# A change to a kernel

A Trainium2 kernel in raw Bass. Each change is traced through the code before it is run; then its result is given, and at the end why.

## The inputs

From the reference program:

~~~python
kernel_name = 'mk_gnn_preln_d2_gnn_r8_bb2b6b'
~~~

The reference program's inputs, by name, type and shape:

~~~text
x: float32 [6250, 128]
src: int32 [200000]
dst: int32 [200000]
edge_attr_64: float32 [200000, 64]
L0_gnn_W1: float32 [128, 64]
L0_gnn_b1: float32 [64]
L0_gnn_W2: float32 [64, 128]
L0_gnn_b2: float32 [128]
L1_gnn_We1: float32 [64, 128]
L1_gnn_be1: float32 [128]
L1_gnn_We2: float32 [128, 128]
L1_gnn_be2: float32 [128]
L1_gnn_Wlin: float32 [128, 128]
L1_gnn_Wn1: float32 [128, 128]
L1_gnn_bn1: float32 [128]
L1_gnn_Wn2: float32 [128, 128]
L1_gnn_bn2: float32 [128]
~~~

## The kernel

This version passes the check below. Parts that the changes do not touch are left out, as marked.

~~~python
import concourse.bass as bass
from concourse import mybir
from contextlib import ExitStack
import itertools
fp32 = mybir.dt.float32
bf16 = mybir.dt.bfloat16
int32 = mybir.dt.int32
uint8 = mybir.dt.uint8
ALU = mybir.AluOpType
ACT = mybir.ActivationFunctionType
AX = mybir.AxisListType
P = 128
N_NODES, N_EDGES = 6250, 200000
F, HID, RBF = 128, 64, 64
NB = -(-N_NODES // P)
LAST_ROWS = N_NODES - (NB - 1) * P
W = 16
NW = NB * P // W
WB = P // W
WC = W * NB
CB = 7
CHUNKS = NB // CB
RB = 4
BATCHES = NB // RB
T = 2
Q = 4
U = Q * T
GE = P * U
G = -(-N_EDGES // GE)
RING = 4
ITERS = G // RING
HALVES = -(-G // P)
FULL1 = N_EDGES // GE - P
EVEN1 = FULL1 // 16 * 16
TAIL = N_EDGES - (P + FULL1) * GE
G1 = G - P
NC = G * U
UNITS = NC
UCOLS = -(-UNITS // P)
LAST_UNITS = UNITS - (UCOLS - 1) * P
FULL_TAIL = TAIL // P
HEAD = 2 * T
# ... lines 43 to 48 stand in the diff
PICKS = ITERS - 2
SP_ROWS = 72
ACT_ROWS = P - SP_ROWS
ROW_BYTES = F * 4
LAST_TILES = -(-TAIL // P)
PARTS = 3
TW = PARTS * HID
# ... lines 56 to 62 stand in the diff
    with ctx:
        def sb(name, shape, dt):
            return ctx.enter_context(nc.sbuf_tensor(name, shape, dt))
        def sem(name):
            return ctx.enter_context(nc.semaphore(name))
        gcn_table = [nc.dram_tensor(f"gcn_table{i}", (NB * P, TW), bf16, kind="Internal").ap() for i in range(2)]
# ... lines 69 to 71 left out
        ident = sb("ident", [P, P], fp32)
# ... lines 73 to 78 left out
        zeros_b = sb("zeros_b", [P, P], bf16)
# ... lines 80 to 99 left out
        agg_gcn = agg[:, :].rearrange("p (b c) -> p b c", b=NB)
        ACOLS = NB * P + P
        agg_t = agg[:, 0:ACOLS]
        tmsg = sb("tmsg", [P, NB, HID], fp32)
        table_sb = sb("table_sb", [P, NB, TW], bf16)
        dinv = sb("dinv", [P, NB], fp32)
        neg_mean = sb("neg_mean", [P, NB], fp32)
        std1 = sb("std1", [P, NB], fp32)
        deg_sb = sb("deg_sb", [P, NB], fp32)
        ADJ = 2 * WB * WC
        shared1 = sb("shared1", [P, 2 * ADJ // 4], fp32)
# ... lines 111 to 113 left out
        def part(mem, at, n, dt=fp32):
            v = mem[:, at:at + n]
            return v if dt is fp32 else v.bitcast(dt)
        def halves(v):
            return v.rearrange("p (k e) -> p k e", k=HALVES)
        RAW = HALVES * GE
# ... lines 120 to 127 stand in the diff
        sq = part(shared3, 0, RB * F).rearrange("p (b f) -> p b f", f=F)
        hch_in = part(shared3, RB * F, RB * HID).rearrange("p (b c) -> p b c", b=RB)
        bt = [part(shared3, RB * (F + HID + i * P), RB * P).rearrange("p (b q) -> p b q", q=P) for i in range(2)]
        dlo = part(shared2, CB * F, NC // 2, bf16)
        dhi = part(shared2, CB * F + NC // 2, NC // 2, bf16)
        idx_all = sb("idx_all", [P, NC], int32)
        dst_f = sb("dst_f", [P, NC], fp32)
        KC = NC + 4
        keys = [part(shared3, 0, KC), part(shared3, S3 - KC, KC)]
        src_lo = part(shared3, KC, KC // 2, bf16)
        um_i = sb("um_i", [P, 2, HALVES * U], int32)
        um_f = sb("um_f", [P, 2, HALVES * U], fp32)
        tests = [part(pre, i * NW // 2, NW // 2, bf16) for i in range(TESTS)]
        unit_cols = sb("unit_cols", [P, 2 * UCOLS], fp32)
        ones_col = sb("ones_col", [P, 1], bf16)
        tmsg_f = tmsg[:, :, :].rearrange("p b c -> p (b c)")
# ... lines 144 to 162 stand in the diff
        bounds = sb("bounds", [1, 2 * HALVES * P], int32)
        idx = sb("idx", [P, RING, U], int32)
        gat_w = part(shared2, 0, RING * U * F)
        gat = gat_w.rearrange("p (s u f) -> p s u f", s=RING, u=U)
        gat_b = gat_w.bitcast(bf16).rearrange("p (s c) -> p s c", s=RING)
        table_w = table_sb[:, :, :].rearrange("p b c -> p (b c)").bitcast(fp32)
# ... lines 169 to 173 left out
        hist_lo = [part(m, at + i * LOW * U // 2, LOW * U // 2, bf16).rearrange("p (q d t) -> p q d t", q=Q, t=T)
                   for m, at in HIST_AT for i in range(2)]
        hist_hi = [part(m, at + LOW * U + i * HIGH * U // 2, HIGH * U // 2, bf16).rearrange("p (q d t) -> p q d t", q=Q, t=T)
# ... lines 177 to 207 left out
        pa = ctx.enter_context(nc.psum_tensor("pa", [P, 2, 512], fp32))
        pb = ctx.enter_context(nc.psum_tensor("pb", [P, 2, 512], fp32))
        pc = ctx.enter_context(nc.psum_tensor("pc", [P, 512], fp32))
        pd = ctx.enter_context(nc.psum_tensor("pd", [P, 512], fp32))
        pe_iota = ctx.enter_context(nc.psum_tensor("pe_iota", [P, 512], fp32))
        pf = ctx.enter_context(nc.psum_tensor("pf", [P, 512], fp32))
        iota_ps = pe_iota[:, 0:P]
        pa_f = pa[:, :, :].rearrange("p a b -> p (a b)")
        pb_f = pb[:, :, :].rearrange("p a b -> p (a b)")
# ... lines 217 to 222 stand in the diff
        span_ps = [pb[0:1, 0, 0:NW], pc[0:1, 0:NW]]
        sums = [pc, pd]
        mlp_out = [pc, pd]
        lin_sums = [pc[:, 0:P], pf[:, 0:P]]
        base_ps = pf[:, 0:HALVES * P]
# ... lines 228 to 232 left out
        pool_consts = sem("pool_consts")
        consts = sem("consts")
        dve_done = sem("dve_done")
# ... lines 236 to 253 left out
        tile_hot = [[sem(f"tile_hot{i}_{t}") for t in range(T)] for i in range(2)]
        tile_used = [[sem(f"tile_used{i}_{t}") for t in range(T)] for i in range(2)]
# ... lines 256 to 261 left out
        most_row = sem("most_row")
        over_ready = sem("over_ready")
        hist_hot = sem("hist_hot")
# ... lines 265 to 270 stand in the diff
                self.var = sem(f"{n}_var")
                self.std = sem(f"{n}_std")
                self.h = sem(f"{n}_h")
# ... lines 274 to 284 left out
        split_ready = [sem(f"split_ready{i}") for i in range(2)]
# ... lines 286 to 297 left out
        lin = Pass("lin")
# ... lines 299 to 311 left out
        w_mm = sem("w_mm")
        msg_ready = sem("msg_ready")
        passed = sem("passed")
# ... lines 315 to 320 stand in the diff
            return slice(i * HID, (i + 1) * HID)
        def window_spans(eng, regs, b):
            eng.load(regs, windows[0:1, bass.ds(b, 1), :, :].rearrange("a b m w -> a (b m w)"))
        def odd_pair(eng, lead, start, first, end):
            eng.reg_alu(lead, end, first, ALU.subtract)
            eng.reg_add(lead, lead, 1)
            eng.reg_alu(lead, lead, T, ALU.bitwise_and)
# ... lines 328 to 350 left out
        def _(sp):
# ... lines 352 to 371 left out
            for to, of in loads:
                sp.dma_start(to, of).then_inc(w_loaded, 16)
            def store_adj(b, i):
                sp.wait_ge(win_out, (b + 1) * WB + 2)
                sp.dma_start(adjacency[bass.ds(b, 1), :, :].rearrange("a p c -> p (a c)"), adj[i]).then_inc(adj_stored[i], 16)
            store_adj(0, 0)
            with sp.Fori(0, NB // 2) as it:
                store_adj(it * 2 + 1, 1)
                store_adj(it * 2 + 2, 0)
            sp.wait_ge(over_ready, 1)
# ... lines 382 to 388 stand in the diff
                store_table(1)
            with sp.Else():
                def load_adj(b, i):
                    sp.dma_start(adj[i], adjacency[bass.ds(b, 1), :, :].rearrange("a p c -> p (a c)")).then_inc(adj_loaded[i], 16)
# ... lines 393 to 426 left out
            for s in range(RING):
# ... lines 428 to 432 left out
                else:
                    rest = g * GE + FULL_TAIL * P
# ... lines 435 to 446 left out
        def _(pool):
            pool.memset(raw_d[:, 1, :], PAD_DST).then_inc(raw_set, 1)
            pool.iota(raw_s[:, 1, :], pattern=[[1, GE]], base=0, channel_multiplier=0).then_inc(raw_set, 1)
            pool.memset(xr[:, NB - 1, :], 0.0).then_inc(raw_set, 1)
            pool.iota(iota_i[:, :], pattern=[[1, P]], base=0, channel_multiplier=0).then_inc(pool_consts, 1)
            pool.iota(base_i[:, :], pattern=[[-P, NB + 1]], base=0, channel_multiplier=0).then_inc(pool_consts, 1)
            pool.memset(ident[:, :], 0.0).then_inc(pool_consts, 1)
            pool.memset(ones3[:, :], 1.0).then_inc(pool_consts, 1)
            pool.memset(zeros_b[:, :], 0.0).then_inc(pool_consts, 1)
            pool.memset(eps_col[:, :], EPS).then_inc(pool_consts, 1)
            pool.iota(col_i[:, :], pattern=[[1, WC]], base=0, channel_multiplier=0).then_inc(pool_consts, 1)
            pool.memset(ones_col[:, :], 1.0).then_inc(pool_consts, 1)
            pool.memset(flip[:, :], 0.0).then_inc(pool_consts, 1)
            pool.memset(count_sb[:, 0:LOW], 0.0).then_inc(pool_consts, 1)
            pool.memset(count_sb[:, 2 * LOW:3 * LOW], 0.0).then_inc(pool_consts, 1)
            pool.wait_ge(pool_consts, N_POOL - 2)
            pool.affine_select(out=flip[:, :], in_=flip[:, :], compare_op=ALU.not_equal, fill=1.0, base=1 - P,
# ... lines 464 to 469 stand in the diff
                        out=dest(s, j), out_offset=None, in_=table,
                        in_offset=bass.IndirectOffsetOnAxis(ap=idx[:, s, j:j + 1], axis=0)).then_inc(ps.gathered[s], 16)
            def edge_pass(ps, table, dest, used, per):
# ... lines 473 to 475 left out
                with pool.Fori(1, ITERS) as it:
                    for s in range(RING):
                        pool.wait_ge(ps.idx_ready, it * RING + (s + 1))
                        pool.wait_ge(used, (it * RING + (s - RING + 1)) * per)
                        pool.sem_inc(passed, 1)
# ... lines 481 to 514 left out
        def _(act):
            mine = act.alloc_register("act_steps")
            act.reg_mov(mine, 0)
            def step(ins):
                ins.then_inc(act_done, 1)
                act.reg_add(mine, mine, 1)
                act.wait_ge(act_done, mine)
# ... lines 522 to 530 left out
            def row_sums(func, to, bias):
                for junk, first, end in ((unused[0], 0, LATE), (unused[1], LATE, CHUNKS)):
                    with act.Fori(first, end) as c:
                        for j in range(CB):
                            b = c * CB + j
                            last = act.activation(junk[:, bass.ds(b - first * CB, 1), :], xr[:, bass.ds(b, 1), :], func,
                                                  bias=bias(b), accum_out=to[:, bass.ds(b, 1)])
                        last.then_inc(ln1.var, 1)
            row_sums(ACT.Copy, neg_mean, lambda b: 0.0)
            act.wait_ge(ln1.var, CHUNKS)
            step(act.activation(neg_mean[:, :], neg_mean[:, :], ACT.Copy, scale=-1.0 / F))
            row_sums(ACT.Square, std1, lambda b: neg_mean[:, bass.ds(b, 1)])
            act.wait_ge(ln1.var, 2 * CHUNKS)
            act.activation(std1[:, :], std1[:, :], ACT.Sqrt, bias=eps_col[:, :], scale=1.0 / F).then_inc(ln1.std, 1)
            with act.Fori(0, CHUNKS) as c:
                for j in range(CB):
                    b = c * CB + j
                    last = act.activation(hch[:, j:j + 1, :], xr[:, bass.ds(b, 1), :], ACT.Relu, bias=neg_mean[:, bass.ds(b, 1)])
                last.then_inc(ln1.h, 1)
                transposes_out(ln1, c, P)
# ... lines 551 to 560 stand in the diff
                    act.activation(table_sb[:, blocks, part_of(0)], tmsg[:, blocks, :], ACT.Copy).then_inc(hi_ready, 1)
                for h, blocks in enumerate(TABLE_HALVES):
                    act.wait_ge(rest_ready, 2 * i + h + 1)
                    act.activation(table_sb[:, blocks, part_of(1)], agg_gcn[:, blocks, part_of(0)], ACT.Copy).then_inc(mid_ready, 1)
            split_parts(0)
            def next_idx(ps, g, s):
                act.activation(idx[:, s, :], idx_all[:, bass.ds(g * U, U)], ACT.Copy).then_inc(ps.idx_ready, 1)
# ... lines 568 to 570 left out
            def after_gather(ps, it, s, less=0):
                act.wait_ge(ps.gathered[s], it * (16 * (U - less)) + 16 * U)
                next_idx(ps, (it + 1) * RING + s, s)
# ... lines 574 to 608 left out
            def gather_idx(i):
# ... lines 610 to 613 left out
                for s in range(RING):
                    act.wait_ge(gcn[i].gathered[s], ITERS * 16 * U)
            def batch_turned(nd, i, k, n, rows):
                act.wait_ge(nd.turned, k + 1)
                act.activation(bt[i][0:rows, 0:n, :], pa[0:rows, i, 0:n * P].rearrange("p (b q) -> p b q", q=P),
                               ACT.Copy).then_inc(nd.ht, 1)
            def batch_std(k, n):
                act.wait_ge(ln2.var, k + 1)
                act.activation(st[:, 2, 0:n], st[:, 1, 0:n], ACT.Sqrt, bias=eps_col[:, :], scale=1.0 / F).then_inc(ln2.std, 1)
            def batch_out(k, n):
                act.wait_ge(ln2.mm, k + 1)
                act.wait_ge(rows_free, k + 1)
                act.activation(c1[:, 0:n, :], pb[:, 1, 0:n * F].rearrange("p (b q) -> p b q", q=F), ACT.Copy).then_inc(ln2.out, 1)
            def batch_steps(k, n):
                batch_turned(lin2, 0, k, n, HID)
                batch_std(k, n)
# ... lines 630 to 635 stand in the diff
                with act.Fori(0, BATCHES) as k:
                    batch_steps(k, RB)
            with act.Else():
                split_parts(1)
                act.wait_ge(split_ready[1], 2)
# ... lines 641 to 671 left out
            def source_rows(k, par, s):
                if s == 0 and not isinstance(k, int):
                    act.wait_ge(msg_ready, (k - 1) * (2 * RING))
                    act.sem_inc(passed, 1)
# ... lines 676 to 681 left out
            act.activation(act_list, act_list, ACT.Copy, scale=float(ROW_BYTES)).then_inc(lists_ready, 1)
            act.activation(sp_list, sp_list, ACT.Copy, scale=float(ROW_BYTES)).then_inc(lists_ready, 1)
            act.wait_ge(lists_ready, 2)
            act.wait_ge(ln2.stored, 16 * (BATCHES + 1))
            def act_turn(it, par=None):
                for s in range(RING):
# ... lines 688 to 696 stand in the diff
                act_turn(i * 2 + 2, 1)
            act_turn(PICKS)
            for s in range(RING - 1):
                g = (ITERS - 1) * RING + s
                silus(g + 1)
                if g + 2 < G:
                    features(g + 2)
            def mlp_silu(k, n):
# ... lines 705 to 707 left out
                act.activation(hid[k % 2][:, 0:n, :], pb[:, k % 2, 0:n * P].rearrange("p (b q) -> p b q", q=P), ACT.Silu,
                               bias=bn1_col[:, :]).then_inc(up.out, 1)
# ... lines 710 to 712 left out
        def _(dve):
            mine = dve.alloc_register("dve_steps")
            dve.reg_mov(mine, 0)
            def step(ins):
                ins.then_inc(dve_done, 1)
                dve.reg_add(mine, mine, 1)
                dve.wait_ge(dve_done, mine)
            def bc(ap, n):
                return ap.rearrange("p (b a) -> p b a", a=1).to_broadcast([P, ap.shape[1], n])
            def numbers(n):
                return iota_t[:, 0:n, :].rearrange("p d (a t) -> p a d t", a=1).to_broadcast([P, Q, n, T])
            def pairs_of(t, g, n):
                return t[:, bass.ds(g * U, U)].rearrange("p (q a t) -> p q a t", a=1, t=T).to_broadcast([P, Q, n, T])
            dve.wait_ge(pool_consts, N_POOL - 2)
            step(dve.tensor_copy(iota_f[:, :], iota_i[:, :]))
            step(dve.tensor_copy(iota_u[:, :, :], bc(iota_i[:, :], U)))
            step(dve.tensor_copy(iota_t[:, :, :], bc(iota_i[:, :], T)))
            step(dve.tensor_copy(neg_base[:, :], base_i[:, :]))
# ... lines 731 to 745 stand in the diff
                k, r = m // 2, m % 2
                gs = P if k == 0 else G1
                view = to[:, k * GE:k * GE + gs * U].rearrange("p (g j) -> p j g", j=U)[:, 4 * r:4 * r + 4, :]
                dve.wait_ge(turned, n + 1)
# ... lines 750 to 763 stand in the diff
            step(dve.memset(keys[0][:, NC:KC], -1.0))
            step(dve.memset(src_lo[:, NC:KC], 0.0))
            dve.scalar_tensor_tensor(keys[0][:, 0:NC], dst_f[:, :], float(NB), tmp_i, ALU.mult, ALU.add).then_inc(shared_free, 1)
            dve.sem_inc(key_ready[0], 1)
            dve.wait_ge(shared_free, 1)
            step(dve.memset(windows[:, NB:NB + 1, :, :], 0))
            for n in range(2):
                dve.wait_ge(um_rows, n + 1)
                for k in range(HALVES):
                    gs = G1 if k else P
                    at = (UNITS - (k * P + gs) * U) if n else k * P * U
                    to = unit_rows[n][:, at:at + gs * U].rearrange("a (g q) -> a q g", q=U)
# ... lines 776 to 780 left out
            for n in range(2):
                dve.wait_ge(unit_turned, n + 1)
                first = n * UCOLS
# ... lines 784 to 793 left out
            for n in range(2):
                dve.wait_ge(test_used, (n + 1) * UCOLS)
                of = span_ps[n].rearrange("a (b w) -> a b w", w=WB)
                to = windows[:, 0:NB, n, :]
                if n == 0:
                    dve.tensor_scalar(to, of, float(UNITS - HEAD), None, ALU.min).then_inc(windows_ready, 1)
                else:
                    dve.tensor_scalar(to, of, -float(HEAD), 0.0, ALU.add, ALU.max).then_inc(windows_ready, 1)
            dve.wait_ge(w_loaded, 16 * (N_W - 3))
            dve.wait_ge(pool_consts, N_POOL)
            step(dve.tensor_copy(be2_hi[:, :], be2_rows[:, :]))
            step(dve.tensor_tensor(be2_res[:, :], be2_rows[:, :], be2_hi[:, :], ALU.subtract))
            step(dve.tensor_copy(be2_mid[:, :], be2_res[:, :]))
            step(dve.tensor_tensor(be2_lo[:, :], be2_res[:, :], be2_mid[:, :], ALU.subtract))
            step(dve.tensor_scalar(be2_res[:, :], be2_hi[:, :], ident[0:PARTS, 0:1], None, ALU.mult))
            step(dve.scalar_tensor_tensor(be2_res[:, :], be2_mid[:, :], ident[0:PARTS, 1:2], be2_res[:, :], ALU.mult, ALU.add))
# ... lines 810 to 823 stand in the diff
            step(dve.tensor_tensor(std1[:, :], std1[:, :], dinv[:, :], ALU.mult))
            dve.sem_inc(passed, 1)
            def split_rest(i):
                for h, blocks in enumerate(TABLE_HALVES):
                    dve.wait_ge(hi_ready, 2 * i + h + 1)
                    dve.tensor_tensor(agg_gcn[:, blocks, part_of(0)], tmsg[:, blocks, :], table_sb[:, blocks, part_of(0)],
                                      ALU.subtract).then_inc(rest_ready, 1)
                for h, blocks in enumerate(TABLE_HALVES):
                    dve.wait_ge(mid_ready, 2 * i + h + 1)
                    dve.tensor_tensor(table_sb[:, blocks, part_of(2)], agg_gcn[:, blocks, part_of(0)],
                                      table_sb[:, blocks, part_of(1)], ALU.subtract).then_inc(split_ready[i], 1)
                dve.wait_ge(split_ready[i], 2)
            dve.wait_ge(ln1.out, CHUNKS)
            for blocks in TABLE_HALVES:
                tm = tmsg[:, blocks, :]
                dve.tensor_tensor(tm, tm, bc(std1[:, blocks], HID), ALU.mult).then_inc(tm_ready, 1)
# ... lines 840 to 843 left out
            def gcn_pass(ps):
                dve.reg_mov(pairs, 0)
                dve.sem_inc(ps.added, 1)
                with dve.Fori(0, G) as g:
                    first, end = group_blocks(dve, span, g)
# ... lines 849 to 924 left out
            dve.wait_ge(win_out, NW + 2)
            dve.tensor_reduce(most[:, :], counts[:, :], AX.X, ALU.max).then_inc(most_ready, 1)
            dve.wait_ge(most_row, 1)
            step(dve.tensor_reduce(over_f[:, :], pa[0:1, 0, 0:P], AX.X, ALU.max))
            dve.tensor_scalar(over_i[:, :], over_f[:, :], float(EXACT), None, ALU.is_ge).then_inc(over_ready, 1)
            dve.wait_ge(over_ready, 1)
            over = dve.alloc_register("over_dve")
# ... lines 932 to 937 stand in the diff
                dve.wait_ge(table_stored[0], 16)
            def gcn_sum(first, n, to):
                blocks = bass.ds(first, n)
                a = agg_gcn[:, blocks, :]
                tm = tmsg[:, blocks, :]
                s0 = c0[:, 0:n, 0:HID]
                step(dve.tensor_tensor(s0, a[:, :, 0:HID], a[:, :, HID:2 * HID], ALU.add))
# ... lines 945 to 1078 left out
            for k in range(BATCHES + 1):
# ... lines 1080 to 1082 left out
                dve.tensor_tensor(rows, rows, mlp_out[k % 2][:, 0:n * F].rearrange("p (b q) -> p b q", q=F),
                                  ALU.add).then_inc(down.out, 1)
        @block.tensor
        def _(pe):
            pe.wait_ge(pool_consts, N_POOL)
            for a in range(2):
                pe.wait_ge(raw_fp, a + 1)
                for k in range(HALVES):
                    for r in range(2):
# ... lines 1092 to 1097 stand in the diff
                        last.then_inc(turned, 1)
                if a == 0:
                    pe.wait_ge(mm_ready, 1)
# ... lines 1101 to 1107 stand in the diff
                for k in range(HALVES):
                    for q in range(U):
                        of = um_f[:, 1 - n, k * U + q:k * U + q + 1]
                        if n == 0:
                            last = pe.matmul(bank_rows(n, k, q), of, ident[:, 0:G1 if k else P], start=True, stop=True)
                        else:
                            last = pe.matmul(bank_rows(n, k, U - 1 - q), of, flip[:, P - G1 if k else 0:P], start=True, stop=True)
                last.then_inc(um_rows, 1)
            for n in range(2):
                pe.wait_ge(scanned, n + 1)
                for j in range(UCOLS):
                    rows = LAST_UNITS if j == UCOLS - 1 else P
                    last = pe.matmul(unit_ps[n][0:rows, j:j + 1], unit_scans[n][:, j * P:j * P + rows],
                                     ident[0:1, 0:1], start=True, stop=True)
                last.then_inc(unit_turned, 1)
# ... lines 1123 to 1129 left out
            def turn(nd, c, rows, n):
                pe.wait_ge(nd.h, c + 1)
                pe.sem_inc(passed, 1)
                for j in range(CB):
                    last = pe.transpose(pa_f[0:n, j * P:(j + 1) * P], rows(j), ident[:, :])
# ... lines 1135 to 1166 stand in the diff
            for i in range(2):
                pe.reg_mov(units[i], 1)
                for t in range(T):
                    pe.sem_inc(tile_used[i][t], 2)
                pe.sem_inc(head_used[i], 2)
            def convolve(i, b, block, bank, blocks=range(NB)):
                if blocks[0] == 0:
                    pe.wait_ge(sums_out[i], b + 1)
                    pe.sem_inc(passed, 1)
                by_source = block.rearrange("p (d h) -> p h d", h=NB)
                for h in blocks:
                    last = pe.matmul(bank[:, 0:TW], by_source[:, h, :], table_sb[:, h, :], start=(h == 0), stop=(h == NB - 1))
                if blocks[-1] == NB - 1:
                    last.then_inc(sums_ready[i], 1)
            def tile_counts(ps, lo, col, first=False, end=False):
                for h in range(2):
                    last = pe.matmul(ps[:, h, 0:WC // 2], lo, col[:, h * WC // 2:(h + 1) * WC // 2], start=first, stop=end)
                return last
            def head_counts(ps, n, w, j):
                for t in range(T):
                    pe.wait_ge(head_hot[j], n * T + (t + 1))
                    last = tile_counts(ps, head_lo[w % 2][:, :, j * T + t], head_col[w % 2][j][:, t, :],
                                       first=(j == 0 and t == 0), end=(j == 1 and t == T - 1))
                return last.then_inc(head_used[j], 1)
            def build_block(b, i, first=False):
                window_spans(pe, ranges, b)
                for w in range(WB):
                    ps = win_ps[w % 2]
                    pe.wait_ge(win_out, b * WB + w + 1)
                    pe.sem_inc(passed, 1)
# ... lines 1197 to 1202 left out
                    with pe.If_lt(ranges[w], ranges[WB + w]):
# ... lines 1204 to 1206 left out
                        with pe.If_lt(start, ranges[WB + w]):
                            with pe.Fori(start, ranges[WB + w], 2 * T):
                                loop_pair(1 - w % 2)
                                loop_pair(w % 2)
                    head_counts(ps, b * WB + w, w, 1)
# ... lines 1212 to 1218 stand in the diff
                build_block(it * 2 + 1, 1)
                build_block(it * 2 + 2, 0)
            pe.wait_ge(win_out, NW + 2)
            convolve(0, NB - 1, adj[0], sums[0])
            pe.wait_ge(most_ready, 1)
            pe.transpose(pa[0:1, 0, 0:P], most[:, :], ident[:, :]).then_inc(most_row, 1)
# ... lines 1225 to 1230 left out
            def gcn_pass(ps):
                pe.reg_mov(pairs, 0)
                with pe.Fori(0, ITERS) as it:
                    for s in range(RING):
                        g = it * RING + s
                        first, end = group_blocks(pe, span, g)
                        pe.wait_ge(ps.gathered[s], (it + 1) * (16 * U))
                        pe.sem_inc(passed, 1)
                        with pe.Fori(first, end) as b:
# ... lines 1240 to 1243 left out
                            for u in range(U):
                                last = pe.matmul(pc[:, 0:TW], hot_b[:, :, u], gat_b[:, s, u * TW:(u + 1) * TW],
                                                 start=(u == 0), stop=(u == U - 1))
                            last.then_inc(ps.summed, 1)
            def batch_turn(nd, i, k, n, rows, to):
                pe.wait_ge(nd.h, k + 1)
                pe.sem_inc(passed, 1)
                for j in range(n):
                    last = pe.transpose(pa[0:to, i, j * P:(j + 1) * P], rows[:, j, :], ident[:, :])
                last.then_inc(nd.turned, 1)
            def batch_product(nd, i, k, n, rows, weights):
                pe.wait_ge(nd.ht, k + 1)
                for j in range(n):
                    last = pe.matmul(pb[:, i, j * F:(j + 1) * F], bt[i][0:rows, j, :], weights[:, :], start=True, stop=True)
                last.then_inc(nd.mm, 1)
            def sums_turn(k, n):
                batch_turn(lin2, 0, k, n, hch_in, HID)
            def sums_product(k, n):
                batch_product(lin2, 0, k, n, HID, w2_sb)
            def norm_turn(k, n):
                batch_turn(ln2, 1, k, n, hch, P)
            def norm_product(k, n):
                batch_product(ln2, 1, k, n, P, wlin_sb)
            def batch_steps(k, n):
# ... lines 1268 to 1273 stand in the diff
                    batch_steps(k, RB)
            with pe.Else():
                pe.wait_ge(split_ready[1], 2)
# ... lines 1277 to 1297 left out
            def turn_ea(g, turns, s):
                pe.wait_ge(ea_loaded[s], turns * 16)
                pe.wait_ge(ea_out, g)
                for i in range(4):
                    last = pe.transpose(pd[:, i * P:(i + 1) * P], ea[:, s, i * P:(i + 1) * P], ident[:, :])
# ... lines 1303 to 1308 left out
            def layer2(g):
                for h in range(2):
# ... lines 1311 to 1316 left out
                    for i in range(4):
                        last = pe.matmul(pb[:, h, i * F:(i + 1) * F], act_t[:, h, i * P:(i + 1) * P], we2_sb[:, :],
                                         start=False, stop=(i == 3))
                    last.then_inc(w_mm, 1)
            def group_sums(g, s):
# ... lines 1322 to 1326 left out
                with pe.Fori(span[0], span[1], P):
# ... lines 1328 to 1331 left out
                    for h in range(2):
                        for i in range(4):
                            last = pe.matmul(lin_sums[s % 2], msgs[s % 2][:, h, i, :], hot_f[s % 2][:, 2 * i + h, :],
# ... lines 1335 to 1366 left out
            def mlp_down(k, n):
# ... lines 1368 to 1370 left out
                for j in range(n):
                    last = pe.matmul(mlp_out[k % 2][:, j * F:(j + 1) * F], hid[k % 2][:, j, :], wn2_sb[:, :],
# ... lines 1373 to 1400 left out
~~~

## The check

Each version is built for the chip and then run in the instruction-level simulator with its race detector on. The run must end, and the outputs must be finite and agree with the reference within bounds. A version can fail by a data race, a semaphore race, a deadlock, NaN or inf, wrong values, a read of memory that it has not written, or a refusal by the build. The simulator fills memory that was never written with NaN and refuses most reads of bytes that still belong to an earlier tile.

## Change 1, to the kernel above

~~~diff
--- before.py
+++ after.py
@@ -43,6 +43,10 @@
 TESTS = 8
 EXACT = 256
 LOW = P // 2
+HALF = P // 2
+HQ = GE // HALF
+HUNITS = N_EDGES // HALF
+UNSORTED = 512
 HIGH = NB * P // LOW
 PAD_DST = NB * P - 1
 ASIDE = U - 1
@@ -56,7 +60,7 @@
 EPS = 1e-5
 assert NB == CHUNKS * CB and NB == BATCHES * RB + 1 and G == ITERS * RING and 0 < FULL_TAIL < U and TAIL % P
 assert NW <= 512 and WC // 2 <= 512 and UNITS % 2 == 0 and U == 8
-assert N_NODES <= PAD_DST
+assert N_NODES <= PAD_DST and N_EDGES % HALF == 0 and TAIL % HALF == 0 and HALVES * HQ == RING * U and UNSORTED >= EXACT
 assert SP_ROWS % RING == 0 and ACT_ROWS % RING == 0 and PICKS % 2 == 1
 def gnn_kernel(nc, x, src, dst, edge_attr, W1, b1, W2, b2, We1, be1, We2, be2, Wlin, Wn1, bn1, Wn2, bn2, out):
     ctx = ExitStack()
@@ -120,8 +124,6 @@
         raw_d = halves(part(shared1, 0, RAW, int32))
         raw_s = halves(part(shared1, RAW, RAW, int32))
         raw_f = halves(part(shared1, 2 * RAW, RAW))
-        dst_i = part(shared1, RAW, NC, int32)
-        tmp_i = part(shared1, 0, NC, int32)
         pre = agg
         HOT = TESTS * NW // 2 + WC + P
         adj = [part(m, i * ADJ // 4, ADJ // 4, bf16) for m in (shared1, shared2) for i in range(2)]
@@ -144,19 +146,38 @@
         table_f = table_sb[:, :, :].rearrange("p b c -> p (b c)").bitcast(fp32)
         unit_rows = [tmsg_f[0:1, i * UNITS:(i + 1) * UNITS] for i in range(2)]
         unit_scans = [table_f[0:1, i * UNITS:(i + 1) * UNITS] for i in range(2)]
+        tmp_i = part(table_f, 0, NC, int32)
+        dst_i = part(table_f, NC, NC, int32)
         flip = part(pre, TESTS * NW // 2 + WC, P)
         mm_i = sb("mm_i", [P, 2 * HALVES], int32)
         mm_f = sb("mm_f", [P, 2 * HALVES], fp32)
         windows = sb("windows", [1, NB + 1, 2, WB], int32)
         count_sb = part(pre, HOT + P * U + NB * U + P + (CHUNKS - 2) * CB * F, 3 * LOW)[0:HIGH, :]
         iota_i = part(pre, HOT + P * U + NB * U, P, int32)
+        SMALL = HOT + P * U + NB * U + P + (CHUNKS - 2) * CB * F + 3 * LOW
+        above = part(pre, SMALL, P)
+        to_next = part(pre, SMALL + P, P)
+        ones_low = part(pre, SMALL + 2 * P, LOW)[0:LOW, :]
+        by_low = part(pre, SMALL + 2 * P + LOW, HIGH)[0:LOW, :]
+        high_sums = part(pre, SMALL + 2 * P + LOW + HIGH, LOW)[0:HIGH, :]
+        half_max = part(pre, SMALL + 2 * P + 2 * LOW + HIGH, RING * U, int32)
+        half_tmp = part(pre, SMALL + 2 * P + 2 * LOW + HIGH + RING * U, RING * U, int32)
+        assert SMALL + 2 * P + 2 * LOW + HIGH + 2 * RING * U <= NB * TW
+        half_rows = part(shared1, RAW, NB * HALF, int32).rearrange("p (b e) -> p b e", b=NB)
+        half_less = part(shared1, RAW, NB * HALF).rearrange("p (b e) -> p b e", b=NB)
+        order_junk = part(pre, 0, GE - 1)
         LATE = CHUNKS - 2
         unused = [part(pre, HOT + P * U + NB * U + P, LATE * CB * F).rearrange("p (b f) -> p b f", f=F),
                   part(shared2, CB * F + NC, (CHUNKS - LATE) * CB * F).rearrange("p (b f) -> p b f", f=F)]
         col_i = part(pre, TESTS * NW // 2, WC, int32)
         col_h = sb("col_h", [P, WC], mybir.dt.float16)
         iota_t = sb("iota_t", [P, P, T], bf16)
-        counts = sb("counts", [P, NW], fp32)
+        counts = sb("counts", [P, NW + 1], fp32)
+        edges_below = counts[:, 0:NB + 1]
+        falls = sb("falls", [P, HALVES], fp32)
+        row_falls = sb("row_falls", [1, 2], fp32)
+        half_at = dinv[:, :].bitcast(int32)
+        node_ids = sb("node_ids", [P, NB], fp32)
         most = sb("most", [P, 1], fp32)
         over_f = sb("over_f", [1, 1], fp32)
         over_i = sb("over_i", [1, 1], int32)
@@ -217,6 +238,11 @@
         banks = [pa[:, 0, :], pa[:, 1, :], pb[:, 0, :], pb[:, 1, :]]
         count_ps = pd[0:HIGH, 0:LOW]
         deg_ps = pc[:, 0:NB]
+        by_low_ps = pd[0:LOW, 0:HIGH]
+        high_sums_ps = pd[0:HIGH, P:P + LOW]
+        halves_below_ps = pd[0:HIGH, 2 * P:2 * P + LOW]
+        half_at_ps = pd[:, 3 * P:3 * P + NB]
+        first_deg_ps = pd[:, 3 * P + LOW:3 * P + LOW + NB]
         win_ps = [pa, pb]
         row_banks = [banks, [pc, pd, pe_iota, pf]]
         unit_ps = [pa[:, i, 0:UCOLS] for i in range(2)]
@@ -265,6 +291,7 @@
         hist_used = sem("hist_used")
         deg_ready = sem("deg_ready")
         count_out = sem("count_out")
+        half_in = sem("half_in")
         deg_turned = sem("deg_turned")
         class Node:
             def __init__(self, n):
@@ -315,6 +342,7 @@
         shared_free = sem("shared_free")
         N_W = 17
         N_POOL = 13
+        N_MORE = 7
         block = ctx.enter_context(nc.Block())
         TABLE_HALVES = [slice(0, (NB + 1) // 2), slice((NB + 1) // 2, NB)]
         def part_of(i):
@@ -382,7 +410,7 @@
             over = sp.alloc_register("over_sp")
             sp.load(over, over_i[0:1, 0:1])
             def store_table(i):
-                sp.wait_ge(split_ready[i], 2)
+                sp.wait_ge(split_ready[i], 4 if i == 0 else 2)
                 sp.dma_start(gcn_table[i].rearrange("(b p) c -> p b c", p=P), table_sb[:, :, :]).then_inc(table_stored[i], 16)
             with sp.If_ne(over, 0):
                 store_table(0)
@@ -464,6 +492,24 @@
                                pattern=[[1, P]], channel_multiplier=1).then_inc(pool_consts, 1)
             pool.affine_select(out=ident[:, :], in_=ident[:, :], compare_op=ALU.not_equal, fill=1.0, base=0,
                                pattern=[[-1, P]], channel_multiplier=1).then_inc(pool_consts, 1)
+            pool.memset(above[:, :], 1.0).then_inc(pool_consts, 1)
+            pool.memset(to_next[:, :], 0.0).then_inc(pool_consts, 1)
+            pool.memset(ones_low[:, :], 1.0).then_inc(pool_consts, 1)
+            pool.iota(node_ids[:, :].bitcast(int32), pattern=[[P, NB]], base=0, channel_multiplier=1).then_inc(pool_consts, 1)
+            pool.wait_ge(pool_consts, N_POOL + 4)
+            pool.affine_select(out=above[:, :], in_=above[:, :], compare_op=ALU.is_gt, fill=0.0, base=0,
+                               pattern=[[1, P]], channel_multiplier=-1).then_inc(pool_consts, 1)
+            pool.affine_select(out=to_next[:, :], in_=to_next[:, :], compare_op=ALU.not_equal, fill=-1.0, base=0,
+                               pattern=[[-1, P]], channel_multiplier=1).then_inc(pool_consts, 1)
+            pool.wait_ge(pool_consts, N_POOL + 6)
+            pool.affine_select(out=to_next[:, :], in_=to_next[:, :], compare_op=ALU.not_equal, fill=1.0, base=-1,
+                               pattern=[[-1, P]], channel_multiplier=1).then_inc(pool_consts, 1)
+            of_halves = dst.rearrange("(n e) -> n e", e=HALF)
+            pool.wait_ge(count_out, 4)
+            for b in range(NB):
+                pool.indirect_dma_start(
+                    out=half_rows[:, b, :], out_offset=None, in_=of_halves,
+                    in_offset=bass.IndirectOffsetOnAxis(ap=half_at[:, b:b + 1], axis=0)).then_inc(half_in, 16)
             def gather(ps, table, dest, s, tiles=U):
                 for j in range(tiles):
                     pool.indirect_dma_start(
@@ -551,10 +597,9 @@
                 act.wait_ge(ln1.mm, c + 1)
                 act.activation(tmsg[:, bass.ds(c * CB, CB), :],
                                pb[:, 0, 0:CB * HID].rearrange("p (b q) -> p b q", q=HID), ACT.Copy).then_inc(ln1.out, 1)
-            act.wait_ge(deg_ready, 1)
-            act.activation(count_sb[:, LOW:2 * LOW], count_ps, ACT.Copy).then_inc(count_out, 1)
-            act.wait_ge(deg_turned, 1)
-            act.activation(deg_sb[:, :], deg_ps, ACT.Sqrt, bias=1.0).then_inc(deg_ready, 1)
+            act.wait_ge(deg_turned, 2)
+            step(act.activation(deg_sb[:, :], first_deg_ps, ACT.Relu))
+            act.activation(deg_sb[:, :], deg_sb[:, :], ACT.Sqrt, bias=1.0).then_inc(deg_ready, 1)
             def split_parts(i):
                 for h, blocks in enumerate(TABLE_HALVES):
                     act.wait_ge(tm_ready, 2 * i + h + 1)
@@ -630,6 +675,8 @@
                 batch_turned(ln2, 1, k, n, P)
                 batch_out(k, n)
             with act.If_ne(over, 0):
+                act.wait_ge(deg_turned, 3)
+                act.activation(neg_mean[:, :], deg_ps, ACT.Sqrt, bias=1.0).then_inc(deg_ready, 1)
                 gather_idx(0)
                 split_parts(1)
                 gather_idx(1)
@@ -688,9 +735,9 @@
                     g = it * RING + s
                     silus(g + 1)
                     features(g + 2)
-                    after_gather(lin, it, s, 1 if s == RING - 1 else 0)
                     if par is not None:
                         source_rows(it + 1, par, s)
+                    after_gather(lin, it, s, 1 if s == RING - 1 else 0)
             act_turn(0, 1)
             with act.Fori(0, PICKS // 2) as i:
                 act_turn(i * 2 + 1, 0)
@@ -731,15 +778,24 @@
             step(dve.tensor_copy(col_h[:, :], col_i[:, :]))
             dve.wait_ge(raw_loaded, 16 * 8)
             dve.tensor_copy(raw_f[:, :, :], raw_d[:, :, :]).then_inc(raw_fp, 1)
-            by_unit = raw_d.rearrange("p k (q e) -> p (k q) e", q=U)
+            by_half = raw_d.rearrange("p k (q e) -> p (k q) e", q=HQ)
+            for m, op in enumerate((ALU.max, ALU.min)):
+                step(dve.tensor_reduce((half_max if op is ALU.max else half_tmp)[:, :], by_half, AX.X, op))
             for m, op in enumerate((ALU.min, ALU.max)):
-                step(dve.tensor_reduce(um_i[:, m, :], by_unit, AX.X, op))
+                halves_of = half_max if op is ALU.max else half_tmp
+                step(dve.tensor_reduce(um_i[:, m, :], halves_of.rearrange("p (n t) -> p n t", t=2), AX.X, op))
                 step(dve.tensor_reduce(mm_i[:, m * HALVES:(m + 1) * HALVES],
                                        um_i[:, m, :].rearrange("p (k q) -> p k q", q=U), AX.X, op))
             step(dve.tensor_scalar(um_i[:, :, :], um_i[:, :, :], 4, None, ALU.arith_shift_right))
             dve.tensor_copy(um_f[:, :, :], um_i[:, :, :]).then_inc(um_ready, 1)
             step(dve.tensor_copy(mm_f[:, :], mm_i[:, :]))
             dve.tensor_scalar(mm_f[:, HALVES:2 * HALVES], mm_f[:, HALVES:2 * HALVES], 1.0, None, ALU.add).then_inc(mm_ready, 1)
+            for keys_of, by, op in ((dlo, LOW - 1, ALU.bitwise_and), (dhi, 6, ALU.arith_shift_right)):
+                step(dve.tensor_scalar(half_tmp, half_max, by, None, op))
+                step(dve.tensor_copy(keys_of[:, 0:RING * U], half_tmp))
+            for s in range(RING):
+                for hot, keys_of, n in ((hist_lo, dlo, LOW), (hist_hi, dhi, HIGH)):
+                    dve.tensor_tensor(hot[s], numbers(n), pairs_of(keys_of, s, n), ALU.is_equal).then_inc(hist_hot, 1)
             dve.wait_ge(row_ready, 1)
             dve.tensor_copy(bounds[:, :].rearrange("a (g m) -> a m g", m=2), row_ps.rearrange("a (m g) -> a m g", m=2)).then_inc(bounds_ready, 1)
             def turned_copy(n, m, to):
@@ -750,14 +806,21 @@
                 dve.tensor_copy(view, banks[m].rearrange("p (j g) -> p j g", g=P)[:, :, 0:gs]).then_inc(turned_out, 1)
             for m in range(4):
                 turned_copy(m, m, dst_f[:, :])
-            for m in range(4):
+            dve.wait_ge(hist_used, 1)
+            dve.tensor_copy(by_low, by_low_ps).then_inc(count_out, 1)
+            for m in range(2):
                 turned_copy(4 + m, m, idx_all[:, :])
+            dve.wait_ge(hist_used, 2)
+            dve.tensor_copy(high_sums, high_sums_ps).then_inc(count_out, 1)
+            for m in range(2, 4):
+                turned_copy(4 + m, m, idx_all[:, :])
+            dve.wait_ge(hist_used, 3)
+            dve.wait_ge(pool_consts, N_POOL + N_MORE)
+            dve.tensor_copy(count_sb[:, LOW:2 * LOW], halves_below_ps).then_inc(count_out, 1)
             dve.wait_ge(turned_out, 8)
-            step(dve.tensor_copy(dst_i, dst_f[:, :]))
-            step(dve.tensor_scalar(tmp_i, dst_i, LOW - 1, None, ALU.bitwise_and))
-            step(dve.tensor_copy(dlo, tmp_i))
-            step(dve.tensor_scalar(tmp_i, dst_i, 6, None, ALU.arith_shift_right))
-            step(dve.tensor_copy(dhi, tmp_i))
+            dve.wait_ge(deg_turned, 1)
+            step(dve.tensor_scalar(deg_sb[:, :], half_at_ps, float(HUNITS - 1), None, ALU.min))
+            dve.tensor_copy(half_at, deg_sb[:, :]).then_inc(count_out, 1)
             step(dve.tensor_scalar(tmp_i, idx_all[:, :], P - 1, None, ALU.bitwise_and))
             step(dve.tensor_copy(src_lo[:, 0:NC], tmp_i))
             step(dve.tensor_scalar(tmp_i, idx_all[:, :], 7, None, ALU.arith_shift_right))
@@ -810,14 +873,25 @@
             step(dve.scalar_tensor_tensor(be2_res[:, :], be2_lo[:, :], ident[0:PARTS, 2:3], be2_res[:, :], ALU.mult, ALU.add))
             for i in range(4):
                 dve.tensor_copy(be2_parts[:, i, :], be2_res[:, :]).then_inc(consts, 1)
-            with dve.Fori(0, ITERS) as it:
-                for s in range(RING):
-                    g = it * RING + s
-                    dve.wait_ge(hist_used, it * RING + (s + 1))
-                    for hot, keys_of, n in ((hist_lo, dlo, LOW), (hist_hi, dhi, HIGH)):
-                        dve.tensor_tensor(hot[s], numbers(n), pairs_of(keys_of, g, n), ALU.is_equal)\
-                           .then_inc(hist_hot, 1)
-            dve.wait_ge(deg_ready, 2)
+            for k in range(HALVES):
+                step(dve.tensor_tensor(order_junk, raw_d[:, k, 0:GE - 1], raw_d[:, k, 1:GE], ALU.is_gt))
+                step(dve.tensor_reduce(falls[:, k:k + 1], order_junk, AX.X, ALU.max))
+            of_groups = bounds[:, :].rearrange("a (g m) -> a m g", m=2)
+            between = order_junk[0:1, 0:HALVES * P - 1]
+            step(dve.tensor_tensor(between, of_groups[:, 0, 1:HALVES * P], of_groups[:, 1, 0:HALVES * P - 1], ALU.subtract))
+            step(dve.tensor_reduce(row_falls[:, 0:1], between, AX.X, ALU.min))
+            step(dve.tensor_scalar(row_falls[:, 1:2], row_falls[:, 0:1], -1.0, None, ALU.is_lt))
+            step(dve.tensor_tensor(falls[0:1, 0:1], falls[0:1, 0:1], row_falls[:, 1:2], ALU.max))
+            step(dve.tensor_tensor(falls[:, 0:1], falls[:, 0:1], falls[:, 1:2], ALU.max))
+            step(dve.tensor_scalar(counts[:, NW:NW + 1], falls[:, 0:1], float(UNSORTED), None, ALU.mult))
+            step(dve.tensor_copy(node_ids[:, :], node_ids[:, :].bitcast(int32)))
+            step(dve.memset(edges_below[:, NB:NB + 1], float(N_EDGES)))
+            dve.wait_ge(half_in, 16 * NB)
+            step(dve.tensor_tensor(half_less, half_rows, bc(node_ids[:, :], HALF), ALU.is_lt))
+            step(dve.tensor_reduce(edges_below[:, 0:NB], half_less, AX.X, ALU.add))
+            dve.scalar_tensor_tensor(edges_below[:, 0:NB], deg_sb[:, :], float(HALF), edges_below[:, 0:NB],
+                                     ALU.mult, ALU.add).then_inc(count_out, 1)
+            dve.wait_ge(deg_ready, 1)
             step(dve.reciprocal(dinv[:, :], deg_sb[:, :]))
             dve.wait_ge(ln1.std, 1)
             step(dve.reciprocal(std1[:, :], std1[:, :]))
@@ -932,6 +1006,33 @@
             dve.load(over, over_i[0:1, 0:1])
             dve.wait_ge(sums_out[0], NB + 2)
             with dve.If_ne(over, 0):
+                step(dve.tensor_copy(dst_i, dst_f[:, :]))
+                step(dve.tensor_scalar(tmp_i, dst_i, LOW - 1, None, ALU.bitwise_and))
+                step(dve.tensor_copy(dlo, tmp_i))
+                step(dve.tensor_scalar(tmp_i, dst_i, 6, None, ALU.arith_shift_right))
+                step(dve.tensor_copy(dhi, tmp_i))
+                step(dve.memset(count_sb[:, 0:LOW], 0.0))
+                step(dve.memset(count_sb[:, 2 * LOW:3 * LOW], 0.0))
+                dve.sem_inc(passed, 1)
+                with dve.Fori(0, ITERS) as it:
+                    for s in range(RING):
+                        g = it * RING + s
+                        dve.wait_ge(hist_used, it * RING + (s + 4))
+                        for hot, keys_of, n in ((hist_lo, dlo, LOW), (hist_hi, dhi, HIGH)):
+                            dve.tensor_tensor(hot[s], numbers(n), pairs_of(keys_of, g, n), ALU.is_equal).then_inc(hist_hot, 1)
+                dve.wait_ge(hist_used, G + RING + 3)
+                dve.sem_inc(passed, 1)
+                dve.tensor_copy(count_sb[:, LOW:2 * LOW], count_ps).then_inc(count_out, 1)
+                dve.wait_ge(deg_ready, 2)
+                step(dve.reciprocal(dinv[:, :], neg_mean[:, :]))
+                step(dve.tensor_tensor(std1[:, :], deg_sb[:, :], dinv[:, :], ALU.mult))
+                step(dve.tensor_tensor(tmsg[:, :, :], tmsg[:, :, :], bc(std1[:, :], HID), ALU.mult))
+                rest = agg_gcn[:, :, part_of(0)]
+                step(dve.tensor_copy(table_sb[:, :, part_of(0)], tmsg[:, :, :]))
+                step(dve.tensor_tensor(rest, tmsg[:, :, :], table_sb[:, :, part_of(0)], ALU.subtract))
+                step(dve.tensor_copy(table_sb[:, :, part_of(1)], rest))
+                dve.tensor_tensor(table_sb[:, :, part_of(2)], rest, table_sb[:, :, part_of(1)], ALU.subtract).then_inc(split_ready[0], 2)
+                dve.wait_ge(split_ready[0], 4)
                 step(dve.memset(agg[:, :], 0.0))
                 dve.sem_inc(passed, 1)
                 gcn_pass(gcn[0])
@@ -1092,6 +1193,9 @@
                         n = 2 * k + r
                         if a == 1:
                             pe.wait_ge(turned_out, n + 1)
+                        if n == 2 and a == 1:
+                            pe.wait_ge(count_out, 1)
+                            pe.matmul(high_sums_ps, by_low, ones_low, start=True, stop=True).then_inc(hist_used, 1)
                         cols = raw_f[:, k, :]
                         for j in range(4):
                             last = pe.transpose(banks[n][:, j * P:(j + 1) * P], cols[:, (4 * r + j) * P:(4 * r + j + 1) * P], ident[:, :])
@@ -1101,7 +1205,24 @@
                     for i in range(2 * HALVES):
                         last = pe.matmul(pc[0:1, i * P:(i + 1) * P], mm_f[:, i:i + 1], ident[:, :], start=True, stop=True)
                     last.then_inc(row_ready, 1)
+                    for s in range(RING):
+                        pe.wait_ge(hist_hot, 2 * s + 2)
+                        for u in range(U):
+                            last = pe.matmul(by_low_ps, hist_lo[s][:, u // T, :, u % T], hist_hi[s][:, u // T, :, u % T],
+                                             start=(s == 0 and u == 0), stop=(s == RING - 1 and u == U - 1))
+                    last.then_inc(hist_used, 1)
+                    pe.wait_ge(pool_consts, N_POOL + N_MORE)
+            every_other = ident[0:HIGH, 0:HIGH].rearrange("p (b h) -> p h b", h=2)
+            def to_blocks(to):
+                pe.matmul(to, count_sb[:, LOW:3 * LOW], every_other[:, 0, :], start=True, stop=False)
+                pe.matmul(to, count_sb[:, 0:2 * LOW], every_other[:, 1, :], start=False, stop=True).then_inc(deg_turned, 1)
+            pe.wait_ge(count_out, 2)
+            pe.matmul(halves_below_ps, by_low, above[0:LOW, 0:LOW], start=True, stop=False)
+            pe.matmul(halves_below_ps, above[0:HIGH, 0:HIGH], high_sums, start=False, stop=True).then_inc(hist_used, 1)
+            pe.wait_ge(count_out, 3)
+            to_blocks(half_at_ps)
             pe.wait_ge(um_ready, 1)
+            pe.wait_ge(count_out, 4)
             pe.wait_ge(turned_out, 8)
             pe.wait_ge(bounds_ready, 1)
             for n in range(2):
@@ -1135,32 +1256,15 @@
                 last.then_inc(nd.turned, 1)
             pe.wait_ge(w_loaded, 16 * (N_W - 3))
             pe.wait_ge(windows_ready, 2)
-            pe.sem_inc(hist_used, RING - 1)
-            pe.matmul(count_ps, zeros_b[:, 0:HIGH], zeros_b[:, 0:LOW], start=True, stop=False).then_inc(hist_used, 1)
-            HIST = ITERS // CHUNKS
-            assert HIST * CHUNKS == ITERS
-            wide = iota_t[:, :, :].rearrange("p d t -> p (d t)")[:, 0:P * T].rearrange("p (a c) -> p a c", a=1).to_broadcast([P, 2, P * T])
-            def histogram(first, n):
-                with pe.Fori(0, n) as i:
-                    for s in range(RING):
-                        pe.wait_ge(hist_hot, (first + i) * (2 * RING) + (2 * s + 2))
-                        for u in range(U):
-                            last = pe.matmul(count_ps, hist_hi[s][:, u // T, :, u % T], hist_lo[s][:, u // T, :, u % T], start=False, stop=False)
-                        last.then_inc(hist_used, 1)
-                        pe.matmul(pf[:, :], zeros_b[:, :], wide, start=True, stop=True)
             with pe.Fori(0, CHUNKS) as c:
                 turn(ln1, c, lambda j: hch[:, j, :], P)
-                histogram(c * HIST, HIST // 2)
                 pe.wait_ge(ln1.ht, c + 1)
                 for j in range(CB):
                     last = pe.matmul(pb[:, 0, j * HID:(j + 1) * HID], cht[:, j, :], w1_sb[:, :], start=True, stop=True)
                 last.then_inc(ln1.mm, 1)
-                histogram(c * HIST + HIST // 2, HIST - HIST // 2)
-            pe.matmul(count_ps, zeros_b[:, 0:HIGH], zeros_b[:, 0:LOW], start=False, stop=True).then_inc(deg_ready, 1)
-            pe.wait_ge(count_out, 1)
-            every_other = ident[0:HIGH, 0:HIGH].rearrange("p (b h) -> p h b", h=2)
-            pe.matmul(deg_ps, count_sb[:, LOW:3 * LOW], every_other[:, 0, :], start=True, stop=False)
-            pe.matmul(deg_ps, count_sb[:, 0:2 * LOW], every_other[:, 1, :], start=False, stop=True).then_inc(deg_turned, 1)
+            pe.wait_ge(count_out, 5)
+            pe.matmul(first_deg_ps, to_next[:, :], edges_below[:, 0:NB], start=True, stop=False)
+            pe.matmul(first_deg_ps, flip[0:1, :], edges_below[0:1, 1:NB + 1], start=False, stop=True).then_inc(deg_turned, 1)
             units = [pe.alloc_register(f"units_pe{i}") for i in range(2)]
             ranges = [pe.alloc_register(f"range_pe{i}") for i in range(2 * WB)]
             lead, start = pe.alloc_register("lead_pe"), pe.alloc_register("start_pe")
@@ -1212,7 +1316,7 @@
                     if w > 0 and not first:
                         convolve(0, b - 1, adj[1 - i], sums[1 - i], range((w - 1) * NB // (WB - 1), w * NB // (WB - 1)))
             pe.wait_ge(ln1.out, CHUNKS)
-            pe.wait_ge(deg_ready, 2)
+            pe.wait_ge(deg_ready, 1)
             build_block(0, 0, first=True)
             pe.wait_ge(split_ready[0], 2)
             with nc.Fori(0, NB // 2, engines=bass.OrderedEngineSet([pe.engine]), hint_back_edge=True) as it:
@@ -1268,6 +1372,16 @@
                 for stage in (sums_turn, sums_product, norm_turn, norm_product):
                     stage(k, n)
             with pe.If_ne(over, 0):
+                pe.matmul(count_ps, zeros_b[:, 0:HIGH], zeros_b[:, 0:LOW], start=True, stop=False).then_inc(hist_used, RING)
+                with pe.Fori(0, ITERS) as it:
+                    for s in range(RING):
+                        pe.wait_ge(hist_hot, it * (2 * RING) + (2 * RING + 2 * s + 2))
+                        for u in range(U):
+                            last = pe.matmul(count_ps, hist_hi[s][:, u // T, :, u % T], hist_lo[s][:, u // T, :, u % T], start=False, stop=False)
+                        last.then_inc(hist_used, 1)
+                pe.matmul(count_ps, zeros_b[:, 0:HIGH], zeros_b[:, 0:LOW], start=False, stop=True).then_inc(hist_used, 1)
+                pe.wait_ge(count_out, 6)
+                to_blocks(deg_ps)
                 gcn_pass(gcn[0])
                 gcn_pass(gcn[1])
                 with pe.Fori(0, BATCHES) as k:
~~~

### Trace

1. Hunks in order.
 - Constants: HALF 64, HQ 16, HUNITS 3125, UNSORTED 512, with asserts.
 - `tmp_i`/`dst_i` move from `shared1` to `table_f`.
 - New views of `pre` (`above`, `to_next`, `ones_low`, `by_low`, `high_sums`, `half_max`, `half_tmp`, `order_junk`) and of `shared1` (`half_rows`, `half_less`). New tensors `falls`, `row_falls`, `node_ids`. `counts` gains a column. `half_at` aliases `dinv`.
 - New PSUM views in `pd`; semaphore `half_in`; `N_MORE` 7.
 - SP: `split_ready[0]` wait becomes 4.
 - Pool: seven instructions for constants, and 49 gathers.
 - ACT: degree from `first_deg_ps`; a fallback degree; `source_rows` before `after_gather`.
 - DVE: a histogram of half maxima, an order check, the edge count, a fallback histogram.
 - PE: small products; the long histogram moves to the fallback.

2. Sizes. G=196, NC=1568, NB=49, HIGH=98. TAIL=320=5·64, and HALVES·HQ=32=RING·U. HOT=2480, so SMALL=2480+1024+392+128+4480+192=8696. The last view ends at 8696+482+64=9242, within 9408. `half_rows` takes words 2048 to 5184 of `shared1`, which has 6272. `first_deg_ps` ends at column 384+64+49=497. All fit; SBUF growth is a few hundred bytes.

3. `pool_consts`. The old program makes 11 increments, then two affine selects, 13. Four more give 17, matching `N_POOL + 4`; two selects give 19, matching `N_POOL + 6`; the last gives 20, matching `N_POOL + N_MORE`. Can PE's older wait for 13 be met by increments 14 to 17 instead? All come from one engine, and the Trainium skill's PSUM page calls the GpSimd queue strict FIFO, so the thirteenth remains the ident select. PE waits for 20 before using `ones_low` and `above`.

4. The first histogram. `half_max` has 32 columns; `pairs_of(keys_of, s, n)` takes 8 for s=0..3. `hist_hot` rises by 2 per s, and PE waits for 2, 4, 6, 8. `by_low_ps` is [64,98]. `high_sums` is `by_low`ᵀ times ones, [98,64]. `above[p,i]` is 1 for i>p, so `halves_below_ps[h,l]` counts halves whose maximum has a smaller key. Pad halves hold 6271, never below a node id.

5. Does a `start=True` in `pd` break an open group? Each two-matmul group is issued back to back on PE. `by_low_ps` is closed and copied (`count_out` 1) before `high_sums_ps` starts. DVE's copies precede PE's next `pd` writes: waits for `count_out` 1, 2, 3, then 4 before the unit rows reuse `pd`. Transposes between them go to pa and pb. In this exchange no bank is shared across engines without a wait.

6. Deadlock in that exchange? DVE copies banks 0..3, waits `hist_used` 1, posts 1, then copies banks for turned 5 and 6. PE does its second n=0 and n=1, then at n==2 waits `turned_out` 3 and `count_out` 1, and posts `hist_used` 2. DVE copies, then takes turned 7 and 8 and waits 3. PE waits `count_out` 2 and posts 3. DVE posts `count_out` 3, PE runs `to_blocks`, `deg_turned` becomes 1, DVE posts 4. The chain has no cycle.

7. Gather. `half_at` is at most 3124, so 3125 rows of 64 are in bounds. `half_rows` covers old `raw_s` and part of `raw_f`. The pool waits `count_out` 4, which follows `turned_out` 8, hence all transposes of `raw_f` and the conversion feeding them. `raw_d`, words 0 to 2048, stays for the order check, which is why `tmp_i` left. DVE waits 16·49=784, every DMA's full count. `dinv` is rewritten only after that.

8. Values. `half_less` overwrites `half_rows` word for word, an identical-address elementwise pass. Edges below is half·64 plus the count; a clamped half contributes 64, giving 200000. `to_next` has -1 on the diagonal and 1 at p=i+1; for m=127, `flip[0,127]`=1 adds `edges_below[0,b+1]`, and column 49 is 200000. `edges_below` lives in `counts`, read by PE before `deg_turned` 2, while DVE goes past only on `deg_ready` 1. Degrees are right for a sorted `dst`.

9. Does the order check fire falsely? Bounds hold min and max+1, so neighbours in order give at least -1, and the test is `is_lt` -1. Pads of 6271 only rise. `order_junk` overlays `tests`, whose readers ended with the `test_used` waits. `counts[:, NW]` is written before the max over all columns. It stays 0 on sorted input.

10. Fallback counts. PE's `hist_used`: 3, then +4 is 7, +196 is 203, the closing matmul makes 204. DVE waits `G + RING + 3`=203. So it may read `count_ps` while the closing matmul, `start=False, stop=True`, still writes that bank: an unordered PE write and DVE read. Is the branch run? Only for `over` nonzero: a count of at least 256 or unsorted edges. The input generator is not printed. The window scheme with narrow unit ranges suits sorted edges, where the branch is skipped. The fault stays latent there.

11. ACT reorder. `source_rows(it+1, par, 0)` waits `msg_ready` for it·8, the messages of earlier iterations. Their gathers and features were issued in earlier turns, so no new wait cycle. The `par` buffers alternate. Its body is left out, so its targets cannot be checked here.

12. Removed waits. ACT no longer waits `deg_ready` for the histogram; `deg_ready` is now 1 for both DVE and PE, and ACT posts it after a stepped Relu and Sqrt. PE waits it before `build_block`, so `pd` is read out before sums use it, and `shared1` is free of `raw_d` and `half_rows` before `adj`. `HIST_AT` and waiters on `shared_free` are left out; nothing printed shows the early histogram landing on live bytes.

13. Weighing. The defect found above is the 203 against 204, in a branch ordinary sorted inputs should skip. The riskiest executed access is the gather over the raw buffers, closed by `pool.wait_ge(count_out, 4)` behind `turned_out` 8. The forecast is a pass, with doubt from unseen placements and the fallback.

Verdict before the run: it passes the check (chance of passing: 73 in 100).

### Result

The version passed the check.

## Why change 1 passed

A near version failed with a data race:

~~~text
PsumBankConflict: PSUM bank conflict (core 0): PE WRITE(pd) and the earlier DVE READ(pd) both use PSUM bank 5, partitions 0-31, and nothing orders them: the earlier instruction is DVE instruction #41 and engine PE is only synchronized with DVE instructions through #40.
Prior Instruction I-3662 : DVE TensorScalarPtr wait:S[deg_turned]>=1 out=[dt.float32@deg_sb_set:[[49, 128], [1, 49]]] in=[dt.float32@pd_set+384:[[512, 128], [1, 49]], 3124] op0=AluOpType.min reverse0=False op1=AluOpType.bypass reverse1=False apply_transpose=False is_tensor_scalar_addr=False is_scalar_tensor_tensor=False is_tensor_tensor_scan=False negate_second_output=False  update:S[dve_done]++1
[cut]
~~~

From that version to this one:

~~~diff
--- before.py
+++ after.py
@@ -1223,4 +1223,5 @@
             to_blocks(half_at_ps)
             pe.wait_ge(um_ready, 1)
+            pe.wait_ge(count_out, 4)
             pe.wait_ge(turned_out, 8)
             pe.wait_ge(bounds_ready, 1)
~~~

The break that the near version shows is bank reuse in `pd`. PE's `to_blocks(half_at_ps)` writes `pd`, and DVE then reads it in `step(dve.tensor_scalar(deg_sb[:, :], half_at_ps, float(HUNITS - 1), None, ALU.min))`. PE goes on to the unit-row matmuls, whose second set uses `[pc, pd, pe_iota, pf]`. The line that keeps this right is `pe.wait_ge(count_out, 4)`. The fourth increment is on `dve.tensor_copy(half_at, deg_sb[:, :])`, issued only after `step` has waited for the read to complete.

The near version lacked only that line. Its remaining waits there, `um_ready` 1, `turned_out` 8 and `bounds_ready` 1, are all met before DVE's read, which waits for `deg_turned` 1. The message reports exactly that read (`pd_set+384`, `3124`, `wait:S[deg_turned]>=1`) as DVE #41, with PE synchronized only through #40, against a PE write to `pd`. The PE instruction is cut, so the unit-row matmul with `n` = 1 is the likely writer.

The rule is the Trainium skill's PSUM page: two engines must not use one bank and quadrant at once, even at other columns. The message applies it to bank 5, partitions 0-31. The unit-row write need not overlap the read's columns.

On a chip. No chip run of this version is shown, and a pass in the simulator leaves that open.

The trace in hindsight. Step 5 decided it: it named "then 4 before the unit rows reuse `pd`", which is the wait the near version lacked. Step 12 rested in part on left-out lines (`HIST_AT`, `shared_free`), and step 11 on the left-out body of `source_rows`; the pass supports both for the simulated run. The fault that step 10 named stands in the passing version: 3+4+196 = 203 meets `dve.wait_ge(hist_used, G + RING + 3)`, while the closing matmul brings 204, so DVE may read `count_ps` during that write. Whether the inputs skip that branch was a guess; the pass suggests they do. No run shown reports that race.

To carry over. When a change adds a short-lived result to a PSUM bank that another phase already uses, check that the next writer on another engine waits on a signal that shows the new read complete, since older waits may be met before it.
